# A change to a kernel

A Trainium2 kernel in raw Bass. Each change is traced through the code before it is run; then its result is given, and at the end why.

## The inputs

From the reference program:

~~~python
kernel_name = 'mk_decoder_preln_d1_seqx_r4_3f988f'
~~~

The reference program's inputs, by name, type and shape:

~~~text
x: float32 [4, 512, 512]
ctx_1024: float32 [4, 512, 256]
L0_attn_Wq: float32 [512, 512]
L0_attn_Wk: float32 [512, 512]
L0_attn_Wv: float32 [512, 512]
L0_attn_Wo: float32 [512, 512]
L0_xattn_Wq: float32 [128, 256]
L0_xattn_bq: float32 [128]
L0_xattn_Wk: float32 [128, 256]
L0_xattn_bk: float32 [128]
L0_ffn_gate_W_packed: int32 [4096, 256]
L0_ffn_gate_scales: float32 [4096, 16]
L0_ffn_up_W_packed: int32 [4096, 256]
L0_ffn_up_scales: float32 [4096, 16]
L0_ffn_down_W_packed: int32 [512, 2048]
L0_ffn_down_scales: float32 [512, 128]
~~~

## The kernel

This version passes the check below. Parts that the changes do not touch are left out, as marked.

~~~python
from contextlib import ExitStack
import numpy as np
import concourse.bass as bass
from concourse import mybir
F32 = mybir.dt.float32
F16 = mybir.dt.float16
I32 = mybir.dt.int32
U32 = mybir.dt.uint32
I16 = mybir.dt.int16
U8 = mybir.dt.uint8
ALU = mybir.AluOpType
ACT = mybir.ActivationFunctionType
AX = mybir.AxisListType
RMAX = bass.bass_isa.ReduceOp.max
P = 128
B, T, D = 4, 512, 512
HEADS, DH = 16, 32
C, DX = 256, 128
F = 4096
QBLOCK = 32
TT = T // P
KT = D // P
HG = HEADS // 4
UNITS = HG * TT
NB = F // 256
HALF = 768
EPS = 1e-5
XS = 2.0 ** 11
QS = 2.0 ** -18
# ... lines 30 to 36 left out
class Steps:
    def __init__(self, eng, sem, base, per):
        self.eng, self.sem, self.base, self.per, self.k = eng, sem, base, per, 0
    def mark(self, ins):
        ins.then_inc(self.sem, 1)
        self.k += 1
    def settle(self):
        self.eng.wait_ge(self.sem, self.base + self.k)
    def end(self):
        assert self.k == self.per, (self.k, self.per)
def decoder_layer(nc, x, ctx_1024, Wq, Wk, Wv, Wo, xWq, xbq, xWk, xbk, gate_p, gate_s, up_p, up_s, down_p, down_s, out):
    with ExitStack() as ctx:
        def sem(name):
            return ctx.enter_context(nc.semaphore(name))
        def psum(name, shape, dt):
            return ctx.enter_context(nc.psum_tensor(name, shape, dt))
        def keep(name, shape, dt):
# ... lines 54 to 59 stand in the diff
        fac = keep("fac", [P, 7], F32)
        ifac = keep("ifac", [P, 7], F32)
        col = keep("col", [P, 12], F32)
        C_EXP, C_NEXP, C_O, C_G, C_I, C_OUT, C_SG, C_SU, C_SD = (col[:, i:i + 1] for i in range(9))
        tmpc = keep("tmpc", [P, 4], F32)
        first = ExitStack()
        def sb(name, shape, dt):
            return first.enter_context(nc.sbuf_tensor(name, shape, dt))
        stack = sb("stack", [P, 2, HEADS, T], F16)
        w_raw = stack[:].rearrange("p a h t -> p (a h t)").bitcast(F32).rearrange("p (w k n) -> p w k n", w=4, k=KT)
        w_split = sb("w_split", [P, 2, 4, KT, D], F16)
        xn = sb("xn", [P, TT, D], F32)
        xt = sb("xt", [P, 2, KT, T], F16)
        qk = sb("qk", [P, 4, 2, T], F16)
        V = sb("V", [P, TT, D], F32)
        v_tail = sb("v_tail", [P, 2, D], F32)
        prob = sb("prob", [P, 2, 4, T], F32)
        prob_t = sb("prob_t", [P, 2, 4, T], F32)
        o_t = sb("o_t", [P, 2, HG, T], F16)
        att_t = sb("att_t", [P, 2, KT, T], F16)
        c_in = sb("c_in", [P, TT, C], F32)
        c_t = prob_t[:, 0, 0:2, :]
        qk_x = prob_t[:, 1, 0:2, :]
        e_p = prob[:, 0, :, :]
# ... lines 84 to 89 stand in the diff
        ones = V[:].rearrange("p t d -> p (t d)")[:, 0:5 * P]
        o_raw = o_t[:].rearrange("p a h t -> p (a h t)").bitcast(F32)
        gs_in = o_raw[:, 0:1024].rearrange("p (i n k) -> p i n k", i=2, k=D // QBLOCK)
        ds_in = o_raw[:, 1024:1536].rearrange("p (t k) -> p t k", t=KT)
        gu_st = [prob[0:16].rearrange("p a j t -> p (a j t)"), prob_t[0:16].rearrange("p a j t -> p (a j t)")]
        d_st = v_tail[:, 0]
        most = sb("most", [P, 7], F32)
        most_all = sb("most_all", [P, 7], F32)
        expo = sb("expo", [P, 2, 7], I32)
        pk_in = sb("pk_in", [P, 6, C], I32)
        pk_16 = sb("pk_16", [P, 6, C], F16)
        pk_t = sb("pk_t", [P, 2, HALF], I16)
        st6 = sb("st6", [P, TT, 6], F32)
        mv = sb("mv", [P, TT, 2], F32)
        var = sb("var", [P, TT], F32)
        rs = sb("rs", [P, 2, TT], F32)
# ... lines 106 to 113 stand in the diff
        first.close()
        second = ExitStack()
        def sb2(name, shape, dt):
            return second.enter_context(nc.sbuf_tensor(name, shape, dt))
        ring = sb2("ring", [P, 2, 8, 2, HALF], F16)
        xf = sb2("xf", [P, 2, 2, KT, T], F16)
        pk_in2 = sb2("pk_in2", [P, 2, HALF], I16)
        sc_in = sb2("sc_in", [P, 2, HALF], F32)
        bits = sb2("bits", [P, 2, HALF // 2], U32)
        codes = sb2("codes", [P, 2, HALF // 2], U32)
        w_full = sb2("w_full", [P, 2, HALF], F32)
        g_sb = sb2("g_sb", [P, 2, T], F32)
# ... lines 126 to 132 left out
        ld_w, ld_s, ld_x0, ld_x, ld_small = (sem(n) for n in ("ld_w", "ld_s", "ld_x0", "ld_x", "ld_small"))
        ld_ctx, ld_pk = sem("ld_ctx"), sem("ld_pk")
        const_ones, const_done = sem("const_ones"), sem("const_done")
        most_done, all_done, fac_step = sem("most_done"), sem("all_done"), sem("fac_step")
        w_hi, w_lo = sem("w_hi"), sem("w_lo")
        st_full, st_out, st_stored = sem("st_full"), sem("st_out"), sem("st_stored")
        xw_full, xw_done = sem("xw_full"), sem("xw_done")
        ln_step = [sem(f"ln{i}_step") for i in range(3)]
        ln_done = [sem(f"ln{i}_done") for i in range(3)]
        spread_full = [sem(f"spread{i}_full") for i in range(3)]
        spread_hi = [sem(f"spread{i}_hi") for i in range(3)]
        spread_lo = [sem(f"spread{i}_lo") for i in range(3)]
# ... lines 145 to 152 stand in the diff
            sem(n) for n in ("en_full", "en_max", "en_exp", "en_step", "att_full", "att_hi", "att_lo"))
        pk_conv, pk_full, pk_out0, pk_out1, pk_stored = (sem(n) for n in ("pk_conv", "pk_full", "pk_out0", "pk_out1", "pk_stored"))
        xf_stored = sem("xf_stored")
        in_pk, in_xf = [sem("in_pk0"), sem("in_pk1")], [sem("in_xf0"), sem("in_xf1")]
        dq_step, dq_full, dq_hi, dq_lo = (sem(n) for n in ("dq_step", "dq_full", "dq_hi", "dq_lo"))
        g_full, u_full, g_out, sq_out, cube_out, th_out = (sem(n) for n in ("g_full", "u_full", "g_out", "sq_out", "cube_out", "th_out"))
        gel_out, int_out, hid_hi, hid_lo, down_done, acc_full, acc_out = (
# ... lines 160 to 167 stand in the diff
            eng.sem_inc(passed, 1)
        def walk(body):
            def run(eng):
                with eng.Fori(0, B - 1) as n:
                    body(n, False)
                body(B - 1, True)
            return run
# ... lines 175 to 180 stand in the diff
            for i, src in enumerate((gate_s, up_s)):
                sp.dma_start(gs_in[:, i].rearrange("p (n r) k -> p n (r k)", r=2),
                             src.rearrange("(n p r) k -> p n (r k)", p=P, r=2)).then_inc(ld_s, 16)
            sp.dma_start(ds_in[:], down_s.rearrange("(t p) k -> p t k", p=P)).then_inc(ld_s, 16)
            for i, (w, bv) in enumerate(((xWq, xbq), (xWk, xbk))):
                sp.dma_start(xw[:, i], w).then_inc(ld_small, 16)
                sp.dma_start(xb[:, i:i + 1], bv.rearrange("(p a) -> p a", a=1)).then_inc(ld_small, 16)
            for b in range(1, B):
                sp.dma_start(X[:, b * TT:(b + 1) * TT, :], x[b].rearrange("(t p) d -> p t d", p=P)).then_inc(ld_x, 16)
            def load_ctx(n):
                if not isinstance(n, int) or n > 0:
                    sp.wait_ge(ct_full, n * 2)
# ... lines 193 to 206 stand in the diff
                for kk in range(2):
                    hb, piece = (0, kk) if i == 0 else (kk, 2 * (1 - kk))
                    dst = scale_t.rearrange("(n a) k c -> k n a c", a=2)[:, :, hb, 256 * piece:256 * piece + 256]
                    sp.dma_start(dst, gu_st[i][8 * kk:8 * kk + 8, :].rearrange("k (n c) -> k n c", n=NB)).then_inc(st_stored, 16)
            sp.wait_ge(st_out, 17)
# ... lines 212 to 241 stand in the diff
                sp.dma_start(pk_in2[:, slot], packed_t[bass.ds(hb, 1)].rearrange("a p c -> p (a c)")).then_inc(in_pk[ready], 16)
                rows = scale_t[bass.ds(hb, 1)]
                sp.dma_start(sc_in[:, slot], bass.AP(rows.tensor, rows.offset, [[HALF, 8], [0, 16], [1, HALF]])).then_inc(in_pk[ready], 16)
            def load_xf(b, slot, ready):
                sp.dma_start(xf[:, slot].rearrange("p a k t -> p (a k t)"),
                             xf_dram[bass.ds(b, 1)].rearrange("a p c -> p (a c)")).then_inc(in_xf[ready], 16)
            load_xf(0, 0, 0)
            for hb in range(4):
                if hb >= 2:
                    sp.wait_ge(dq_full, hb - 1)
                load_half(hb, hb % 2, hb % 2)
            def mlp_loads(i2, odd, dequant, nxt):
# ... lines 254 to 274 left out
            sp.wait_ge(out_stored, 16 * B)
        @block.gpsimd
        def _(pool):
            nc.gpsimd.memset(ones[:], 1.0).then_inc(const_ones, 1)
            pool.wait_ge(const_ones, 1)
            nc.gpsimd.affine_select(out=mask[:], in_=ones[:], compare_op=ALU.is_ge, fill=0.0, base=3 * P,
                                    pattern=[[-1, 5 * P]], channel_multiplier=1).then_inc(const_done, 1)
            nc.gpsimd.affine_select(out=ident[:], in_=ones[:, 0:P], compare_op=ALU.is_equal, fill=0.0, base=0,
# ... lines 283 to 288 stand in the diff
                pool.wait_ge(v_out, n * TT + TT)
                nc.gpsimd.tensor_tensor(v_tail[:, 1], V[:, 2], V[:, 3], ALU.add).then_inc(vt_step, 1)
                pool.wait_ge(vt_step, n * 2 + 1)
                nc.gpsimd.tensor_tensor(v_tail[:, 0], v_tail[:, 1], V[:, 1], ALU.add).then_inc(vt_step, 1)
# ... lines 293 to 307 stand in the diff
            def three(o, lhs, rhs, first, stop):
                pe.matmul(o, lhs(0), rhs(0), start=first, stop=False)
                pe.matmul(o, lhs(0), rhs(1), start=False, stop=False)
                return pe.matmul(o, lhs(1), rhs(0), start=False, stop=stop)
            def spread(st, n, banks):
                for k in range(KT):
                    for t in range(TT):
                        if st < 2:
                            src = xn[:, t, P * k:P * k + P]
                        else:
                            src = xn[:, t, 256 * (k // 2) + k % 2:256 * (k // 2) + 256:2]
                        mm = pe.transpose(bank[banks + k][:, P * t:P * t + P], src, ident[:])
                    mm.then_inc(spread_full[st], 1)
            def qkv(n):
                pe.wait_ge(spread_lo[0], n * KT + KT)
                for g in range(12):
                    bk = bank[g % 4]
                    if g >= 4:
                        pe.wait_ge(qk_lo, n * 8 + min(g - 3, 8))
                    for k in range(KT):
                        if g < 8:
                            w, c = g % 2, g // 2
                            mm = three(bk[:], lambda a: w_split[:, a, w, k, P * c:P * c + P], lambda a: xt[:, a, k, :], k == 0, k == KT - 1)
                        else:
# ... lines 332 to 381 stand in the diff
                    mm.then_inc(wo_full, 1)
            def mix(n):
                pe.wait_ge(spread_lo[1], n * KT + KT)
                pe.wait_ge(att_lo, n * KT + KT)
                for t in range(TT):
                    for k in range(KT):
                        mm = three(bank[t][:], lambda a: xt[:, a, k, P * t:P * t + P], lambda a: att_t[:, a, k, :], k == 0, k == KT - 1)
                    mm.then_inc(mix_full, 1)
            def context(n):
                pe.wait_ge(ld_ctx, n * 16 + 16)
                for cc in range(2):
                    for t in range(TT):
                        mm = pe.transpose(bank[4 + cc][:, P * t:P * t + P], c_in[:, t, P * cc:P * cc + P], ident[:])
                    mm.then_inc(ct_full, 1)
                pe.wait_ge(ct_done, n * 2 + 2)
                for i in range(2):
                    for cc in range(2):
                        mm = pe.matmul(bank[6 + i][:], xw_t[:, cc, i, :], c_t[:, cc, :], start=(cc == 0), stop=(cc == 1))
                    mm.then_inc(qkx_full, 1)
# ... lines 401 to 403 left out
                pe.wait_ge(en_step, n * 5 + 5)
                for k in range(KT):
# ... lines 406 to 427 stand in the diff
                    if i > 0:
                        pe.wait_ge(st_out, q + 1)
                    for e in range(4):
                        mm = pe.transpose(bank[q][0:16, P * e:P * e + P], gs_in[:, i, 4 * q + e, :], ident[:])
                    mm.then_inc(st_full, 1)
            pe.wait_ge(st_out, 9)
            for t in range(KT):
                mm = pe.transpose(bank[0][:, P * t:P * t + P], ds_in[:, t, :], ident[:])
            mm.then_inc(st_full, 1)
            pe.wait_ge(ld_small, 64)
            pe.wait_ge(st_out, 10)
            for cc in range(2):
                for i in range(2):
                    mm = pe.transpose(bank[1][:, 256 * cc + P * i:256 * cc + P * i + P], xw[:, i, P * cc:P * cc + P], ident[:])
            mm.then_inc(xw_full, 1)
# ... lines 443 to 447 left out
            qkv(0)
            pe.wait_ge(v_out, TT)
# ... lines 450 to 466 stand in the diff
                    qkv(n + 1)
                    pe.wait_ge(v_out, (n + 2) * TT)
# ... lines 469 to 471 left out
                if not last:
                    pe.wait_ge(x2_done, n * TT + TT)
                    context(n + 1)
                    pe.wait_ge(en_exp, (n + 2) * TT)
# ... lines 476 to 486 stand in the diff
                g4 = 4 * ((it // 4) % 2)
                nbl, r = s // 2, s % 2
# ... lines 489 to 492 left out
                for which in range(2):
                    done = (g_full, u_full)[which]
                    bk = bank[2 * (s % 2) + which]
                    if not (isinstance(it, int) and it == 0 and s < 2):
                        pe.wait_ge((sq_out, int_out)[which], 4 * it + s - 1)
                    for k in range(KT):
# ... lines 499 to 508 left out
                        mm = three(bk[:], w, lambda a: xf[:, par, a, k, :], k == 0, k == KT - 1)
                    mm.then_inc(done, 1)
            def down(it, par, s):
# ... lines 512 to 521 left out
                for t in range(TT):
                    mm = three(bank[4 + t][:], lambda a: hid[:, s % 2, a, P * t:P * t + P], w, s == 0, s == 3)
# ... lines 524 to 540 left out
        def _(act):
            def spread_heads(st, n, banks):
                for k in range(KT):
                    act.wait_ge(spread_full[st], n * KT + k + 1)
                    nc.scalar.activation(xt[:, 0, k, :], bank[banks + k][:], ACT.Copy, scale=XS).then_inc(spread_hi[st], 1)
            def qkv_heads(n):
                for g in range(12):
# ... lines 548 to 575 stand in the diff
                    nc.scalar.copy(c_t[:, cc, :], bank[4 + cc][:]).then_inc(ct_done, 1)
                for i in range(2):
                    act.wait_ge(qkx_full, n * 2 + i + 1)
                    nc.scalar.activation(qk_x[:, i, :], bank[6 + i][:], ACT.Identity, bias=xb[:, i:i + 1]).then_inc(qkx_done, 1)
                for m in range(TT):
                    act.wait_ge(en_max, n * TT + m + 1)
                    nc.scalar.activation(e_p[:, m, :], bank[m][:], ACT.Exp, bias=x_nm[:, m:m + 1],
                                         accum_out=x_den[:, m:m + 1]).then_inc(en_exp, 1)
                for k in range(KT):
                    act.wait_ge(att_full, n * KT + k + 1)
                    nc.scalar.copy(att_t[:, 0, k, :], bank[4 + k][:]).then_inc(att_hi, 1)
# ... lines 587 to 590 left out
            for i in range(2):
                for q in range(8):
                    act.wait_ge(st_full, 8 * i + q + 1)
                    nc.scalar.activation(gu_st[i][:, 512 * q:512 * q + 512], bank[q][0:16, :], ACT.Copy,
                                         scale=(C_SG, C_SU)[i][0:16]).then_inc(st_out, 1)
# ... lines 596 to 598 left out
            nc.scalar.copy(xw_t[:].rearrange("p a b c -> p (a b c)"), bank[1][:]).then_inc(xw_done, 1)
# ... lines 600 to 602 left out
            act.wait_ge(st_stored, 16 * (4 + NB))
            context(0)
            def body(n, last):
# ... lines 606 to 608 left out
                    exp(n, 0, j)
                for u in range(UNITS):
# ... lines 611 to 639 stand in the diff
                nc.scalar.copy(ring[:, 0, slot] if isinstance(slot, int) else ring[:, 0, bass.ds(slot, 1)].rearrange("p a b c -> p (a b) c"),
                               w_full[:]).then_inc(dq_hi, 1)
            def gate(it, s):
                q = s % 2
                step = 4 * it + s
                early = isinstance(it, int) and it == 0 and s < 2
# ... lines 646 to 648 left out
                nc.scalar.activation(g_sb[:, q], bank[2 * q][:], ACT.Copy, scale=C_G).then_inc(g_out, 1)
                if not early:
                    act.wait_ge(cube_out, step - 1)
                nc.scalar.activation(sq[:, q], bank[2 * q][:], ACT.Square, scale=C_G).then_inc(sq_out, 1)
                act.wait_ge(cube_out, step + 1)
                nc.scalar.activation(th[:, q], cube[:, q], ACT.Tanh, scale=GELU_A * GELU_B).then_inc(th_out, 1)
                act.wait_ge(int_out, step + 1)
                if not early:
                    act.wait_ge(down_done, step - 1)
                nc.scalar.copy(hid[:, q, 0], inter[:, q]).then_inc(hid_hi, 1)
            def iteration(it, deq, nxt):
                for s in range(4):
                    if s < 3:
                        gate(it, s + 1)
# ... lines 663 to 670 stand in the diff
            gate(0, 0)
            iteration(0, True, True)
# ... lines 673 to 678 left out
        def _(dve):
            def norm(st, n):
                steps = Steps(dve, ln_step[st], n * LN_STEPS, LN_STEPS)
                tile = lambda t: X[:, t, :] if isinstance(t, int) else X[:, bass.ds(t, 1), :].rearrange("p a d -> p (a d)")
# ... lines 683 to 705 left out
            def spread_tails(st, n, banks):
                for k in range(KT):
                    dve.wait_ge(spread_hi[st], n * KT + k + 1)
                    nc.vector.scalar_tensor_tensor(xt[:, 1, k, :], bank[banks + k][:], XS, xt[:, 0, k, :],
                                                   ALU.mult, ALU.subtract).then_inc(spread_lo[st], 1)
            def qkv_tails(n):
                for g in range(8):
                    dve.wait_ge(qk_hi, n * 8 + g + 1)
                    nc.vector.scalar_tensor_tensor(qk[:, g % 4, 1, :], bank[g % 4][:], QS, qk[:, g % 4, 0, :],
# ... lines 715 to 753 stand in the diff
                    at = n * TT + t
                    xv = X[:, at, :] if isinstance(at, int) else X[:, bass.ds(at, 1), :].rearrange("p a d -> p (a d)")
                    nc.vector.scalar_tensor_tensor(xv, bank[banks + t][:], factor, xv, ALU.mult, ALU.add).then_inc(done, 1)
                alone(dve, done, n * TT + TT)
            def context(n):
# ... lines 759 to 762 left out
                nc.vector.reciprocal(x_rden[:], x_den[:]).then_inc(en_step, 1)
                dve.wait_ge(en_step, n * 5 + 1)
                for m in range(TT):
                    nc.vector.tensor_scalar(e_p[:, m, :], e_p[:, m, :], x_rden[:, m:m + 1], AS, ALU.mult, ALU.mult).then_inc(en_step, 1)
# ... lines 767 to 812 left out
            steps.mark(nc.vector.tensor_tensor(C_OUT, tmpc[:, 0:1], r(SD), ALU.mult))
            steps.settle()
            steps.end()
            for w in range(4):
                dve.wait_ge(w_hi, w + 1)
                nc.vector.scalar_tensor_tensor(w_split[:, 1, w], w_raw[:, w], fac[:, w:w + 1], w_split[:, 0, w],
                                               ALU.mult, ALU.subtract).then_inc(w_lo, 1)
            spread_tails(0, 0, 0)
            dve.wait_ge(w_lo, 4)
# ... lines 822 to 828 stand in the diff
                    norm(0, n + 1)
                for j in range(4):
                    row_max(n, 0, j)
                    if j > 0:
                        shift(n, 0, j - 1)
# ... lines 834 to 861 stand in the diff
                residual(n, wo_full, 4, C_O, x1_done)
                norm(1, n)
                if not last:
                    qkv_tails(n + 1)
                spread_tails(1, n, 4)
                residual(n, mix_full, 0, 1.0 / (XS * AS), x2_done)
                norm(2, n)
# ... lines 869 to 882 stand in the diff
                dve.wait_ge(in_pk[par], 32 * (hb // 2) + 32)
                words = pk_in2[:, par].bitcast(U32)
# ... lines 885 to 969 left out
~~~

## The check

Each version is built for the chip and then run in the instruction-level simulator with its race detector on. The run must end, and the outputs must be finite and agree with the reference within bounds. A version can fail by a data race, a semaphore race, a deadlock, NaN or inf, wrong values, a read of memory that it has not written, or a refusal by the build. The simulator fills memory that was never written with NaN and refuses most reads of bytes that still belong to an earlier tile. The race detector takes semaphore waits and drains, with what follows from them, as order. Queue order serves between TensorE's matmuls and transposes, except in the row-tile case below; on another engine it does not order a compute instruction's write after an earlier compute instruction's read, whatever the distance. It also counts as data races, when nothing orders them, two engines on one PSUM bank and 32-partition quadrant, reads included; two matmuls from different row tiles of one tiling mode into one bank and quadrant; and two Pool instructions in which different Q7 cores both read or both write the same 16 partitions, the cores being counted from each operand's start partition. A wait on an engine's compute instruction covers its earlier compute instructions. Most reads of SBUF or PSUM bytes last written under another tensor's name are refused, padding included.

## Change 1, to the kernel above

~~~diff
--- before.py
+++ after.py
@@ -54,6 +54,7 @@
             return ctx.enter_context(nc.sbuf_tensor(name, shape, dt))
         packed_t = nc.dram_tensor("packed_t", (2 * NB, P, HALF), I16, kind="Internal").ap()
         scale_t = nc.dram_tensor("scale_t", (2 * NB, 8, HALF), F32, kind="Internal").ap()
+        qk_dram = nc.dram_tensor("qk_dram", (2, 2, D, T), F16, kind="Internal").ap()
         xf_dram = nc.dram_tensor("xf_dram", (B, P, 2 * KT * T), F16, kind="Internal").ap()
         bank = [psum(f"bank{i}", [P, 512], F32) for i in range(8)]
         X = keep("X", [P, B * TT, D], F32)
@@ -84,6 +85,9 @@
         xw = sb("xw", [P, 2, C], F32)
         xw_t = sb("xw_t", [P, 2, 2, DX], F32)
         xb = sb("xb", [P, 2], F32)
+        o_sum = sb("o_sum", [P, T], F32)
+        r_den = sb("r_den", [P, 2, P], F32)
+        counts = sb("counts", [P, 3, 32], F32)
         mask = sb("mask", [P, 5 * P], F32)
         ident = sb("ident", [P, P], F32)
         ident16 = sb("ident16", [P, P], F16)
@@ -106,8 +110,6 @@
         rsi = sb("rsi", [P, TT], I32)
         mx = sb("mx", [P, 2, 4], F32)
         nmx = sb("nmx", [P, 2, 4], F32)
-        den = sb("den", [P, 2, 4], F32)
-        rden = sb("rden", [P, 2, 4], F32)
         x_nm = sb("x_nm", [P, 4], F32)
         x_den = sb("x_den", [P, 4], F32)
         x_rden = sb("x_rden", [P, 4], F32)
@@ -145,8 +147,8 @@
         qkv_full, qk_hi, qk_lo, v_out, vt_step = (sem(n) for n in ("qkv_full", "qk_hi", "qk_lo", "v_out", "vt_step"))
         stacked = [sem(f"stacked{i}") for i in range(4)]
         s_full, max_done, shift_done, exp_done = (sem(n) for n in ("s_full", "max_done", "shift_done", "exp_done"))
-        den_step, norm_done, t_full = sem("den_step"), sem("norm_done"), sem("t_full")
-        pt_act, pt_dve, av_done, o_hi, o_lo = (sem(n) for n in ("pt_act", "pt_dve", "av_done", "o_hi", "o_lo"))
+        qk_in, t_full = [sem(f"qk_in{i}") for i in range(4)], sem("t_full")
+        pt_act, pt_dve, av_done, o_step, o_hi, o_lo = (sem(n) for n in ("pt_act", "pt_dve", "av_done", "o_step", "o_hi", "o_lo"))
         wo_full, x1_done, mix_full, x2_done = (sem(n) for n in ("wo_full", "x1_done", "mix_full", "x2_done"))
         ct_full, ct_done, qkx_full, qkx_done = (sem(n) for n in ("ct_full", "ct_done", "qkx_full", "qkx_done"))
         en_full, en_max, en_exp, en_step, att_full, att_hi, att_lo = (
@@ -160,8 +162,7 @@
             sem(n) for n in ("gel_out", "int_out", "hid_hi", "hid_lo", "down_done", "acc_full", "acc_out"))
         out_stored, passed = sem("out_stored"), sem("passed")
         LN_STEPS = 4 + 4 + 3 + 9
-        DEN_STEPS = {0: 2, 1: 2, 2: 1, 3: 1}
-        UNIT_DEN = [sum(DEN_STEPS[v % TT] for v in range(u)) for u in range(UNITS + 1)]
+        ROWS = 4 * UNITS
         wide = [min(T, (i + 2) * P) for i in range(TT)]
         def alone(eng, sem, value):
             eng.wait_ge(sem, value)
@@ -175,6 +176,7 @@
         block = ctx.enter_context(nc.Block())
         @block.sync
         def _(sp):
+            sp.sem_inc(xf_stored, 16)
             sp.dma_start(X[:, 0:TT, :], x[0].rearrange("(t p) d -> p t d", p=P)).then_inc(ld_x0, 16)
             for w, src in enumerate((Wq, Wk, Wv, Wo)):
                 sp.dma_start(w_raw[:, w], src.rearrange("(k p) n -> p k n", p=P)).then_inc(ld_w, 16)
@@ -193,14 +195,20 @@
                 sp.dma_start(c_in[:], ctx_1024[n].rearrange("(t p) c -> p t c", p=P) if isinstance(n, int)
                              else ctx_1024[bass.ds(n, 1)].rearrange("a (t p) c -> p (a t) c", p=P)).then_inc(ld_ctx, 16)
             def stack_heads(n):
+                def fetch(g):
+                    c, which = g // 2, g % 2
+                    sp.wait_ge(qk_in[g % 4], n * 32 + 16 * (g // 4) + 16)
+                    for part in range(4):
+                        hl = part % 2 if which == 0 else part // 2
+                        sp.dma_start(stack[32 * part:32 * part + 32, which, 4 * c:4 * c + 4, :],
+                                     qk_dram[which, hl, P * c:P * c + P, :].rearrange("(j d) t -> d j t", d=DH)).then_inc(stacked[g % 4], 16)
                 for g in range(2 * HG):
                     c, which = g // 2, g % 2
                     sp.wait_ge(qk_lo, n * 2 * HG + g + 1)
-                    for j in range(4):
-                        for part in range(4):
-                            hl = part % 2 if which == 0 else part // 2
-                            sp.dma_start(stack[32 * part:32 * part + 32, which, 4 * c + j, :],
-                                         qk[32 * j:32 * j + 32, g % 4, hl, :]).then_inc(stacked[g % 4], 16)
+                    sp.dma_start(qk_dram[which, :, P * c:P * c + P, :].rearrange("a p t -> p a t"), qk[:, g % 4]).then_inc(qk_in[g % 4], 16)
+                    if g > 0:
+                        fetch(g - 1)
+                fetch(2 * HG - 1)
             load_ctx(0)
             for i in range(2):
                 sp.wait_ge(st_out, 8 * (i + 1))
@@ -212,30 +220,34 @@
             for nb in range(NB):
                 sp.dma_start(scale_t[2 * nb + 1, :, 256:768], d_st[8 * nb:8 * nb + 8, :]).then_inc(st_stored, 16)
             stack_heads(0)
+            def load_packed(nb):
+                for i, src in enumerate((gate_p, up_p)):
+                    rows = src.rearrange("(n p r) w -> n p r w", p=P, r=2)
+                    sp.dma_start(pk_in[:, 2 * i:2 * i + 2, :], rows[bass.ds(nb, 1)].rearrange("a p r w -> p (a r) w")).then_inc(ld_pk, 16)
+                cols = down_p.rearrange("(t p) (n w) -> n p t w", p=P, w=P)
+                sp.dma_start(pk_in[:, 4:6, :].rearrange("p a (b w) -> p (a b) w", w=P),
+                             cols[bass.ds(nb, 1)].rearrange("a p t w -> p (a t) w")).then_inc(ld_pk, 16)
             def body(n, last):
-                if not last:
-                    load_ctx(n + 1)
-                    stack_heads(n + 1)
+                first_nb = n * (NB // B)
+                load_packed(first_nb)
                 for r in range(NB // B):
-                    nb = n * (NB // B) + r
-                    if r > 0 or not isinstance(n, int) or n > 0:
-                        pass
-                    sp.wait_ge(pk_conv, nb)
-                    for i, src in enumerate((gate_p, up_p)):
-                        rows = src.rearrange("(n p r) w -> n p r w", p=P, r=2)
-                        sp.dma_start(pk_in[:, 2 * i:2 * i + 2, :], rows[bass.ds(nb, 1)].rearrange("a p r w -> p (a r) w")).then_inc(ld_pk, 16)
-                    cols = down_p.rearrange("(t p) (n w) -> n p t w", p=P, w=P)
-                    sp.dma_start(pk_in[:, 4:6, :].rearrange("p a (b w) -> p (a b) w", w=P),
-                                 cols[bass.ds(nb, 1)].rearrange("a p t w -> p (a t) w")).then_inc(ld_pk, 16)
+                    nb = first_nb + r
+                    if r + 1 < NB // B:
+                        sp.wait_ge(pk_conv, nb + 1)
+                        load_packed(nb + 1)
                     sp.wait_ge(pk_out0, nb + 1)
                     sp.dma_start(packed_t[bass.ds(2 * nb, 1)].rearrange("a p c -> p (a c)"), pk_t[:, 0]).then_inc(pk_stored, 16)
                     sp.wait_ge(pk_out1, nb + 1)
                     sp.dma_start(packed_t[bass.ds(2 * nb + 1, 1)].rearrange("a p c -> p (a c)"), pk_t[:, 1]).then_inc(pk_stored, 16)
+                sp.wait_ge(pk_stored, 32 * (first_nb + NB // B))
+                if not last:
+                    load_ctx(n + 1)
+                    stack_heads(n + 1)
                 sp.wait_ge(spread_lo[2], (n + 1) * KT)
                 sp.dma_start(xf_dram[bass.ds(n, 1)].rearrange("a p c -> p (a c)"),
                              xt[:].rearrange("p a k t -> p (a k t)")).then_inc(xf_stored, 16)
             walk(body)(sp)
-            sp.wait_ge(xf_stored, 16 * B)
+            sp.wait_ge(xf_stored, 16 * B + 16)
             sp.wait_ge(pk_stored, 16 * 2 * NB)
             sp.wait_ge(st_stored, 16 * (4 + NB))
             def load_half(hb, slot, ready):
@@ -283,6 +295,8 @@
                                     pattern=[[-1, P]], channel_multiplier=1).then_inc(const_done, 1)
             nc.gpsimd.affine_select(out=ident16[:], in_=ones[:, 0:P], compare_op=ALU.is_equal, fill=0.0, base=0,
                                     pattern=[[-1, P]], channel_multiplier=1).then_inc(const_done, 1)
+            for i in range(3):
+                nc.gpsimd.memset(counts[:, i, :], 1.0 + i).then_inc(const_done, 1)
             pool.wait_ge(most_done, 7)
             nc.gpsimd.partition_all_reduce(most_all[:], most[:], P, RMAX).then_inc(all_done, 1)
             def value_sums(n):
@@ -293,15 +307,16 @@
             pool.wait_ge(st_stored, 16 * (4 + NB))
             value_sums(0)
             def body(n, last):
-                if not last:
-                    value_sums(n + 1)
                 for r in range(NB // B):
                     nb = n * (NB // B) + r
-                    pool.wait_ge(ld_pk, (nb + 1) * 48)
-                    alone(pool, pk_full, 2 * nb)
+                    if r > 0:
+                        pool.wait_ge(pk_full, 2 * nb)
+                    alone(pool, ld_pk, (nb + 1) * 48)
                     nc.gpsimd.tensor_copy(pk_16[:].rearrange("p a w -> p (a w)"),
                                           pk_in[:].rearrange("p a w -> p (a w)").bitcast(U8)
                                           .rearrange("p (c four) -> p c four", four=4)[:, :, 0]).then_inc(pk_conv, 1)
+                if not last:
+                    value_sums(n + 1)
             walk(body)(pool)
         @block.tensor
         def _(pe):
@@ -332,50 +347,55 @@
                             s = g - 8
                             mm = three(bk[:], lambda a: xt[:, a, k, P * s:P * s + P], lambda a: w_split[:, a, 2, k, :], k == 0, k == KT - 1)
                     mm.then_inc(qkv_full, 1)
-            def scores(n, u):
+            def scores(n, u, j):
                 hg, i = u // TT, u % TT
-                if i == 0:
+                if i == 0 and j == 0:
                     for g in (2 * hg, 2 * hg + 1):
-                        pe.wait_ge(stacked[g % 4], n * 512 + 256 * (g // 4) + 256)
-                for j in range(4):
-                    if u > 0:
-                        pe.wait_ge(exp_done, n * 4 * UNITS + 4 * (u - 1) + j + 1)
-                    h = 4 * hg + j
-                    pe.matmul(bank[j][:, 0:wide[i]], stack[:, 0, h, P * i:P * i + P], stack[:, 1, h, 0:wide[i]],
-                              start=True, stop=True).then_inc(s_full, 1)
-            def turn(n, u):
+                        pe.wait_ge(stacked[g % 4], n * 128 + 64 * (g // 4) + 64)
+                if u > 0:
+                    pe.wait_ge(exp_done, n * ROWS + 4 * (u - 1) + j + 1)
+                h = 4 * hg + j
+                pe.matmul(bank[j][:, 0:wide[i]], stack[:, 0, h, P * i:P * i + P], stack[:, 1, h, 0:wide[i]],
+                          start=True, stop=True).then_inc(s_full, 1)
+            def turn(n, u, j):
                 i = u % TT
-                for j in range(4):
-                    pe.wait_ge(norm_done, n * 4 * UNITS + 4 * u + j + 1)
-                    if j < 2 and u == 0:
-                        pass
-                    elif j == 1:
-                        pe.wait_ge(pt_dve, n * UNITS + u)
-                    elif j == 0:
+                pe.wait_ge(exp_done, n * ROWS + 4 * u + j + 1)
+                if j >= 2:
+                    pe.wait_ge(pt_act, n * 3 * UNITS + 3 * u + j - 1)
+                elif u > 0:
+                    if j == 0:
                         pe.wait_ge(pt_act, n * 3 * UNITS + 3 * u)
                     else:
-                        pe.wait_ge(pt_act, n * 3 * UNITS + 3 * u + j - 1)
-                    for k in range(wide[i] // P):
-                        mm = pe.transpose(bank[4 + j % 2][:, P * k:P * k + P], prob[:, u % 2, j, P * k:P * k + P], ident[:])
-                    mm.then_inc(t_full, 1)
+                        pe.wait_ge(pt_dve, n * UNITS + u)
+                    if i == 0:
+                        pe.wait_ge((pk_out0, pk_out1)[j], n * (NB // B) + u // TT)
+                for k in range(wide[i] // P):
+                    mm = pe.transpose(bank[4 + j % 2][:, P * k:P * k + P], prob[:, u % 2, j, P * k:P * k + P], ident[:])
+                mm.then_inc(t_full, 1)
             def values(n, u):
                 hg, i = u // TT, u % TT
                 pe.wait_ge(pt_act, n * 3 * UNITS + 3 * u + 3)
                 pe.wait_ge(pt_dve, n * UNITS + u + 1)
                 if u == 0:
                     pe.wait_ge(vt_step, n * 2 + 2)
-                if i == 0 and hg >= 2:
-                    pe.wait_ge(o_lo, n * HG + hg - 1)
+                if u >= 2:
+                    pe.wait_ge(o_step, n * 2 * UNITS + 2 * u - 2)
                 blocks = wide[i] // P
-                for k in range(blocks):
-                    v = v_tail[:, i, :] if i < 2 and k == blocks - 1 else V[:, k, :]
-                    for j in range(4):
-                        h = 4 * hg + j
-                        mm = pe.matmul(bank[6 + hg % 2][32 * j:32 * j + 32, P * i:P * i + P], v[:, DH * h:DH * h + DH],
-                                       prob_t[:, u % 2, j, P * k:P * k + P], start=(k == 0), stop=(k == blocks - 1))
+                out_bank = bank[6 + u % 2]
+                for what in range(2):
+                    for k in range(blocks):
+                        beyond = k == blocks - 1 and i < TT - 1
+                        v = v_tail[:, i, :] if beyond and i < 2 else V[:, k, :]
+                        for j in range(4):
+                            h = 4 * hg + j
+                            lhs = v[:, DH * h:DH * h + DH] if what == 0 else counts[:, TT - 2 - i if beyond else 0, :]
+                            mm = pe.matmul(out_bank[32 * j:32 * j + 32, P * what:P * what + P], lhs,
+                                           prob_t[:, u % 2, j, P * k:P * k + P], start=(k == 0), stop=(k == blocks - 1))
                 mm.then_inc(av_done, 1)
             def out_proj(n):
                 pe.wait_ge(o_lo, n * HG + HG)
+                pe.wait_ge(pk_out0, (n + 1) * (NB // B))
+                pe.wait_ge(pk_out1, (n + 1) * (NB // B))
                 for t in range(TT):
                     for k in range(KT):
                         mm = three(bank[4 + t][:], lambda a: o_t[:, a, k, P * t:P * t + P], lambda a: w_split[:, a, 3, k, :], k == 0, k == KT - 1)
@@ -406,22 +426,22 @@
                     for m in range(TT):
                         mm = pe.transpose(bank[4 + k][:, P * m:P * m + P], e_p[:, m, P * k:P * k + P], ident[:])
                     mm.then_inc(att_full, 1)
-            def repack(n):
-                for r in range(NB // B):
-                    nb = n * (NB // B) + r
-                    pe.wait_ge(pk_conv, nb + 1)
-                    for half in range(2):
-                        use = 2 * r + half
-                        if use >= 4:
-                            pe.wait_ge((pk_out0, pk_out1)[half], nb - 1)
-                        bk = bank[use % 4][:].bitcast(F16)
-                        tiles = [[(0, 0), (1, 0)], [(0, 1), (1, 1)], [(2, 0), (3, 0)]] if half == 0 else \
-                                [[(2, 1), (3, 1)], [(4, 0), (4, 1)], [(5, 0), (5, 1)]]
-                        for q in range(3):
-                            for e, (a, w) in enumerate(tiles[q]):
-                                mm = pe.transpose(bk[:, 256 * q + P * e:256 * q + P * e + P], pk_16[:, a, P * w:P * w + P], ident16[:])
-                        mm.then_inc(pk_full, 1)
-            pe.wait_ge(const_done, 3)
+            def repack(n, r):
+                nb = n * (NB // B) + r
+                pe.wait_ge(pk_conv, nb + 1)
+                for half in range(2):
+                    if half == 0:
+                        pe.wait_ge(pt_act, n * 3 * UNITS + 3 * (TT * r + 3) + 3)
+                    else:
+                        pe.wait_ge(pt_dve, n * UNITS + TT * r + 4)
+                    bk = bank[4 + half][:].bitcast(F16)
+                    tiles = [[(0, 0), (1, 0)], [(0, 1), (1, 1)], [(2, 0), (3, 0)]] if half == 0 else \
+                            [[(2, 1), (3, 1)], [(4, 0), (4, 1)], [(5, 0), (5, 1)]]
+                    for q in range(3):
+                        for e, (a, w) in enumerate(tiles[q]):
+                            mm = pe.transpose(bk[:, 256 * q + P * e:256 * q + P * e + P], pk_16[:, a, P * w:P * w + P], ident16[:])
+                    mm.then_inc(pk_full, 1)
+            pe.wait_ge(const_done, 6)
             pe.wait_ge(ld_s, 48)
             for i in range(2):
                 for q in range(8):
@@ -450,17 +470,21 @@
             context(0)
             def body(n, last):
                 pe.wait_ge(att_lo, n * KT + KT)
-                scores(n, 0)
+                for j in range(4):
+                    scores(n, 0, j)
                 for u in range(UNITS):
-                    if u + 1 < UNITS:
-                        scores(n, u + 1)
-                    if u > 0:
-                        values(n, u - 1)
-                    turn(n, u)
+                    for j in range(4):
+                        if u + 1 < UNITS:
+                            scores(n, u + 1, j)
+                        if j == 2 and u > 0:
+                            values(n, u - 1)
+                        turn(n, u, j)
+                    if u % TT == TT - 1:
+                        repack(n, u // TT)
                 values(n, UNITS - 1)
                 if not last:
                     pe.wait_ge(ln_done[0], n + 2)
-                    pe.wait_ge(exp_done, (n + 1) * 4 * UNITS)
+                    pe.wait_ge(exp_done, (n + 1) * ROWS)
                     spread(0, n + 1, 0)
                 out_proj(n)
                 if not last:
@@ -476,11 +500,8 @@
                     pe.wait_ge(att_lo, (n + 2) * KT)
                 else:
                     pe.wait_ge(x2_done, n * TT + TT)
-                repack(n)
                 pe.wait_ge(ln_done[2], n + 1)
                 spread(2, n, 4)
-                pe.wait_ge(pk_out0, (n + 1) * (NB // B))
-                pe.wait_ge(pk_out1, (n + 1) * (NB // B))
                 pe.wait_ge(spread_lo[2], (n + 1) * KT)
             walk(body)(pe)
             def gate_up(it, par, s):
@@ -548,28 +569,34 @@
                     act.wait_ge(qkv_full, n * 12 + g + 1)
                     if g < 8:
                         if g >= 4:
-                            act.wait_ge(stacked[g % 4], n * 512 + 256)
+                            act.wait_ge(qk_in[g % 4], n * 32 + 16)
                         elif not isinstance(n, int) or n > 0:
-                            act.wait_ge(stacked[g % 4], n * 512)
+                            act.wait_ge(qk_in[g % 4], n * 32)
                         nc.scalar.activation(qk[:, g % 4, 0, :], bank[g % 4][:], ACT.Copy, scale=QS).then_inc(qk_hi, 1)
                     else:
                         nc.scalar.copy(V[:, g - 8, :], bank[g % 4][:]).then_inc(v_out, 1)
             def exp(n, u, j):
                 i = u % TT
-                act.wait_ge(shift_done, n * 4 * UNITS + 4 * u + j + 1)
+                act.wait_ge(shift_done, n * ROWS + 4 * u + j + 1)
                 if u >= 2:
-                    act.wait_ge(t_full, n * 4 * UNITS + 4 * (u - 2) + j + 1)
-                nc.scalar.activation(prob[:, u % 2, j, 0:wide[i]], bank[j][:, 0:wide[i]], ACT.Exp, bias=nmx[:, u % 2, j:j + 1],
-                                     scale=C_EXP, accum_out=den[:, u % 2, j:j + 1]).then_inc(exp_done, 1)
+                    act.wait_ge(t_full, n * ROWS + 4 * (u - 2) + j + 1)
+                nc.scalar.activation(prob[:, u % 2, j, 0:wide[i]], bank[j][:, 0:wide[i]], ACT.Exp,
+                                     bias=nmx[:, u % 2, j:j + 1]).then_inc(exp_done, 1)
             def turned(n, u, j):
                 i = u % TT
-                act.wait_ge(t_full, n * 4 * UNITS + 4 * u + j + 1)
+                act.wait_ge(t_full, n * ROWS + 4 * u + j + 1)
                 if u >= 2:
                     act.wait_ge(av_done, n * UNITS + u - 1)
                 nc.scalar.copy(prob_t[:, u % 2, j, 0:wide[i]], bank[4 + j % 2][:, 0:wide[i]]).then_inc(pt_act, 1)
             def out_head(n, hg):
-                act.wait_ge(av_done, n * UNITS + 4 * hg + 4)
-                nc.scalar.activation(o_t[:, 0, hg, :], bank[6 + hg % 2][:], ACT.Copy, scale=QS).then_inc(o_hi, 1)
+                act.wait_ge(o_step, n * 2 * UNITS + 8 * hg + 8)
+                nc.scalar.copy(o_t[:, 0, hg, :], o_sum[:]).then_inc(o_hi, 1)
+            def repacked(n, r):
+                nb = n * (NB // B) + r
+                act.wait_ge(pk_full, 2 * nb + 1)
+                if r > 0:
+                    act.wait_ge(pk_stored, 32 * nb)
+                nc.scalar.copy(pk_t[:, 0], bank[4][:].bitcast(F16)[:, 0:HALF]).then_inc(pk_out0, 1)
             def context(n):
                 for cc in range(2):
                     act.wait_ge(ct_full, n * 2 + cc + 1)
@@ -611,29 +638,25 @@
                     for j in range(4):
                         if u + 1 < UNITS:
                             exp(n, u + 1, j)
-                        if j > 0:
-                            turned(n, u, j - 1)
-                    if u > 0 and u % 4 == 0:
-                        out_head(n, u // 4 - 1)
+                        if j < 3:
+                            turned(n, u, j)
+                    if u % TT == TT - 1:
+                        repacked(n, u // TT)
+                    if u % TT == 1 and u > TT:
+                        out_head(n, u // TT - 1)
                 out_head(n, HG - 1)
                 if not last:
-                    if not isinstance(n, int) or n > 0:
-                        act.wait_ge(xf_stored, n * 16)
+                    act.wait_ge(xf_stored, n * 16 + 16)
                     spread_heads(0, n + 1, 0)
                     qkv_heads(n + 1)
-                elif B > 1:
-                    act.wait_ge(xf_stored, n * 16)
+                else:
+                    act.wait_ge(xf_stored, n * 16 + 16)
                 spread_heads(1, n, 4)
                 if not last:
                     context(n + 1)
-                for r in range(NB // B):
-                    nb = n * (NB // B) + r
-                    act.wait_ge(pk_full, 2 * nb + 1)
-                    act.wait_ge(pk_stored, 32 * nb)
-                    nc.scalar.copy(pk_t[:, 0], bank[2 * r % 4][:].bitcast(F16)[:, 0:HALF]).then_inc(pk_out0, 1)
                 spread_heads(2, n, 4)
             walk(body)(act)
-            act.wait_ge(xf_stored, 16 * B)
+            act.wait_ge(xf_stored, 16 * B + 16)
             act.wait_ge(pk_stored, 16 * 2 * NB)
             def dequant(hb, slot):
                 act.wait_ge(dq_full, hb + 1)
@@ -663,8 +686,8 @@
                     elif nxt:
                         gate(it + 1, 0)
                     if s == 0 and deq:
-                        if not isinstance(it, int) or it >= 4:
-                            act.wait_ge(down_done, 4 * (it // 4) * 4)
+                        if not isinstance(it, int) or it > 0:
+                            act.wait_ge(down_done, 4 * it)
                         dequant(it + 4, (it + 4) % 8)
             for hb in range(4):
                 dequant(hb, hb)
@@ -715,39 +738,39 @@
                                                    ALU.mult, ALU.subtract).then_inc(qk_lo, 1)
             def row_max(n, u, j):
                 i = u % TT
-                alone(dve, s_full, n * 4 * UNITS + 4 * u + j + 1)
+                alone(dve, s_full, n * ROWS + 4 * u + j + 1)
                 nc.vector.tensor_tensor_reduce(out=bank[j][:, 0:wide[i]], in0=bank[j][:, 0:wide[i]],
-                                               in1=mask[:, P * (3 - i):P * (3 - i) + wide[i]], scale=1.0,
+                                               in1=mask[:, P * (3 - i):P * (3 - i) + wide[i]], scale=C_EXP,
                                                scalar=0.0 if i < TT - 1 else NEG, op0=ALU.mult, op1=ALU.max,
                                                accum_out=mx[:, u % 2, j:j + 1]).then_inc(max_done, 1)
             def shift(n, u, j):
-                dve.wait_ge(max_done, n * 4 * UNITS + 4 * u + j + 1)
-                nc.vector.tensor_scalar(nmx[:, u % 2, j:j + 1], mx[:, u % 2, j:j + 1], C_NEXP, None, ALU.mult).then_inc(shift_done, 1)
-            def recip(n, u):
-                i = u % TT
-                base = n * UNIT_DEN[UNITS] + UNIT_DEN[u]
-                dve.wait_ge(exp_done, n * 4 * UNITS + 4 * u + 4)
-                beyond = T - wide[i]
-                if DEN_STEPS[i] == 2:
-                    nc.vector.scalar_tensor_tensor(den[:, u % 2, :], prob[:, u % 2, :, wide[i] - 1], float(beyond), den[:, u % 2, :],
-                                                   ALU.mult, ALU.add).then_inc(den_step, 1)
-                    dve.wait_ge(den_step, base + 1)
-                nc.vector.reciprocal(rden[:, u % 2, :], den[:, u % 2, :]).then_inc(den_step, 1)
-                dve.wait_ge(den_step, base + DEN_STEPS[i])
-            def normalise(n, u, j):
-                w = wide[u % TT]
-                nc.vector.tensor_scalar(prob[:, u % 2, j, 0:w], prob[:, u % 2, j, 0:w], rden[:, u % 2, j:j + 1], None,
-                                        ALU.mult).then_inc(norm_done, 1)
+                dve.wait_ge(max_done, n * ROWS + 4 * u + j + 1)
+                nc.vector.tensor_scalar(nmx[:, u % 2, j:j + 1], mx[:, u % 2, j:j + 1], -1.0, None, ALU.mult).then_inc(shift_done, 1)
             def turned(n, u):
                 i = u % TT
-                dve.wait_ge(t_full, n * 4 * UNITS + 4 * u + 4)
+                dve.wait_ge(t_full, n * ROWS + 4 * u + 4)
                 if u >= 2:
                     dve.wait_ge(av_done, n * UNITS + u - 1)
                 nc.vector.tensor_copy(prob_t[:, u % 2, 3, 0:wide[i]], bank[5][:, 0:wide[i]]).then_inc(pt_dve, 1)
+            def divide(n, u):
+                hg, i = u // TT, u % TT
+                dve.wait_ge(av_done, n * UNITS + u + 1)
+                nc.vector.reciprocal(r_den[:, u % 2, :], bank[6 + u % 2][:, P:2 * P]).then_inc(o_step, 1)
+                if i == 0 and hg > 0:
+                    dve.wait_ge(o_hi, n * HG + hg)
+                    dve.wait_ge(o_lo, n * HG + hg)
+                dve.wait_ge(o_step, n * 2 * UNITS + 2 * u + 1)
+                nc.vector.scalar_tensor_tensor(o_sum[:, P * i:P * i + P], bank[6 + u % 2][:, 0:P], QS, r_den[:, u % 2, :],
+                                               ALU.mult, ALU.mult).then_inc(o_step, 1)
             def out_tail(n, hg):
                 dve.wait_ge(o_hi, n * HG + hg + 1)
-                nc.vector.scalar_tensor_tensor(o_t[:, 1, hg, :], bank[6 + hg % 2][:], QS, o_t[:, 0, hg, :],
-                                               ALU.mult, ALU.subtract).then_inc(o_lo, 1)
+                nc.vector.tensor_tensor(o_t[:, 1, hg, :], o_sum[:], o_t[:, 0, hg, :], ALU.subtract).then_inc(o_lo, 1)
+            def repacked(n, r):
+                nb = n * (NB // B) + r
+                dve.wait_ge(pk_full, 2 * nb + 2)
+                if r > 0:
+                    dve.wait_ge(pk_stored, 32 * nb)
+                nc.vector.tensor_copy(pk_t[:, 1], bank[5][:].bitcast(F16)[:, 0:HALF]).then_inc(pk_out1, 1)
             def residual(n, full, banks, factor, done):
                 for t in range(TT):
                     dve.wait_ge(full, n * TT + t + 1)
@@ -822,7 +845,7 @@
             qkv_tails(0)
             context(0)
             context_tails(0)
-            dve.wait_ge(const_done, 3)
+            dve.wait_ge(const_done, 6)
             dve.wait_ge(ld_x, 16 * (B - 1))
             def body(n, last):
                 if not last:
@@ -834,28 +857,25 @@
                 shift(n, 0, 3)
                 for u in range(UNITS):
                     nxt = u + 1 < UNITS
-                    if u > 0:
-                        turned(n, u - 1)
-                    if nxt:
-                        row_max(n, u + 1, 0)
-                        row_max(n, u + 1, 1)
-                        shift(n, u + 1, 0)
-                    recip(n, u)
-                    normalise(n, u, 0)
-                    normalise(n, u, 1)
-                    if nxt:
-                        row_max(n, u + 1, 2)
-                        shift(n, u + 1, 1)
-                    normalise(n, u, 2)
-                    if nxt:
-                        row_max(n, u + 1, 3)
-                        shift(n, u + 1, 2)
-                    normalise(n, u, 3)
+                    for j in range(4):
+                        if u > 0 and j == 0:
+                            turned(n, u - 1)
+                            if u % TT == 0:
+                                repacked(n, u // TT - 1)
+                        if nxt:
+                            row_max(n, u + 1, j)
+                            if j > 0:
+                                shift(n, u + 1, j - 1)
+                        if j == 1 and u % TT == 2 and u > TT:
+                            out_tail(n, u // TT - 1)
+                        if u > 1 and j == 2:
+                            divide(n, u - 2)
                     if nxt:
                         shift(n, u + 1, 3)
-                    if u > 0 and u % 4 == 0:
-                        out_tail(n, u // 4 - 1)
                 turned(n, UNITS - 1)
+                repacked(n, HG - 1)
+                divide(n, UNITS - 2)
+                divide(n, UNITS - 1)
                 out_tail(n, HG - 1)
                 if not last:
                     spread_tails(0, n + 1, 0)
@@ -869,14 +889,9 @@
                 if not last:
                     context(n + 1)
                     context_tails(n + 1)
-                for r in range(NB // B):
-                    nb = n * (NB // B) + r
-                    dve.wait_ge(pk_full, 2 * nb + 2)
-                    dve.wait_ge(pk_stored, 32 * nb)
-                    nc.vector.tensor_copy(pk_t[:, 1], bank[(2 * r + 1) % 4][:].bitcast(F16)[:, 0:HALF]).then_inc(pk_out1, 1)
                 spread_tails(2, n, 4)
             walk(body)(dve)
-            dve.wait_ge(xf_stored, 16 * B)
+            dve.wait_ge(xf_stored, 16 * B + 16)
             dve.wait_ge(pk_stored, 16 * 2 * NB)
             def dequant(hb, slot, par):
                 steps = Steps(dve, dq_step, hb * 6, 6)
~~~

### Trace

1. Hunks in order.
- `qk_dram` is added in DRAM; `o_sum`, `r_den` and `counts` are added in SBUF; `den`/`rden` go.
- Semaphores: `qk_in` (4) and `o_step` are added, `den_step`/`norm_done` are dropped.
- SP: `xf_stored` gets a first `sem_inc` of 16. `stack_heads` goes through `qk_dram`, with 4 fetch DMAs per g in place of 16. Packed loads are moved ahead.
- Pool: three memsets of `counts`; waits reordered; `value_sums` later.
- PE: `scores`/`turn` per j; `values` also forms denominators, in banks 6/7 by u parity; `repack` in banks 4/5 after every fourth unit.
- ACT: the `qk` gate moves from `stacked` to `qk_in`; `exp` loses scale and accumulator; `repacked` and `out_head` change.
- DVE: `row_max` scales; `divide` replaces `recip`/`normalise`; `repacked` moves.
- The MLP `down_done` wait becomes `4 * it`.

2. `qk_dram` contents. The store writes `qk_dram[which, :, P*c:P*c+P, :]` from `qk[:, g % 4]`, [128,2,512] on both sides. `fetch` reads `"(j d) t -> d j t"`, [32,4,512], into `stack[32*part.., which, 4c:4c+4, :]`. Row 128c+32j+d is head 4c+j, as before. Is the store landed before the fetch? `sp.wait_ge(qk_in[g % 4], n * 32 + 16 * (g // 4) + 16)`: for n=0, g=0 it is 16, for g=4 it is 32, each the full count. Store g+4 needs ACT's write of `qk[:, g % 4]`, which waits for `qk_in` 16, so the two stores on one `qk_in` do not overlap. This closes for `qk` and `qk_in`.

3. `stacked` counts. Each fetch adds 4 × 16 = 64; g and g+4 share `stacked[g % 4]`, 128 per n. `scores` waits for `n * 128 + 64 * (g // 4) + 64`: 64 for g=0..3, 128 for g=4..7. Can g+4's increments arrive while g's are incomplete?
- Before, ACT at g>=4 executed `act.wait_ge(stacked[g % 4], n * 512 + 256)`, so `qk` for g+4, and hence its fetches, could not exist until all of g's fetches had landed.
- Now ACT executes `act.wait_ge(qk_in[g % 4], n * 32 + 16)`, which covers the store only.
- SP for n=0: store 0, store 1, fetch(0), store 2, fetch(1), store 3, fetch(2), store 4, fetch(3), store 5, fetch(4). Between fetch(0) and fetch(4) SP waits only on `qk_lo` and `qk_in`, never on `stacked`.
- Does PE close it? `qkv(0)` runs all twelve groups before `scores`, waiting on `qk_lo`; its first `stacked` wait is later. It does not hold fetch(4).

So fetch(0)'s and fetch(4)'s DMAs, eight increments of 16, can be in flight on `stacked[0]` together. PE's wait for 64 can be met by, say, 48 from fetch(0) and 16 from fetch(4). The Trainium skill's DMA page says completion is not FIFO per issuing engine, and that two DMAs in flight sharing a semaphore let a wait pass before the earlier one has landed. The same holds for g=1,5, 2,6 and 3,7.

4. Does a later wait order it before the next n? `scores` at hg=2 waits for 128 on `stacked[0]`, a full count, so n+1 starts clean; only the 64 waits are loose. A PE read of `stack[:, 0, 0:4, :]` after such a pass also has no order against fetch(0)'s write.

5. `xf_stored`. `sp.sem_inc(xf_stored, 16)` is the sequencer's own; ACT waits for `n * 16 + 16`. At n=0 that is 16, and the first DMA follows `spread_lo[2]`, which follows ACT's wait; at n=3 it is 64, the three DMAs plus 16. Closed by that chain.

6. Packed loads. `load_packed(nb + 1)` follows `pk_conv` nb+1, after Pool's wait on `ld_pk` 48(nb+1), so `ld_pk` has one generation in flight. `pk_t` at r=0 has no `pk_stored` wait, but SP waits `32 * (first_nb + NB // B)` before `stack_heads(n + 1)`, and PE reaches the next `repack` only through `stacked`. That order holds.

7. Banks 4/5. `repack` waits `pt_act` 3(4r+3)+3 and `pt_dve` 4r+4, the last copies of unit 4r+3. At the next unit `turn` waits for `(pk_out0, pk_out1)[j]`; `out_proj` waits for both at 4(n+1). Engines stay apart there.

8. Banks 6/7 and `divide`. `values(u)` waits `o_step` 2u-2 for u>=2, i.e. `divide(u-2)` complete (u=2: 2; u=15: 28). The second `start` clears bits after the first group has finished, so its sums remain. `r_den[:, u % 2]` is rewritten after `av_done` u+1, itself behind that wait. Denominator weights: i=0 takes `counts` index 2 (3.0, three blocks), i=1 index 1 (2.0), i=2 index 0 (1.0), matching `v_tail` and `V[:, 3]`. `counts` is written before `const_done` 6, which PE and DVE await.

9. Progress. ACT's `out_head(0)` at u=5 needs `o_step` 8, from `divide(3)` in DVE's trip u=5, needing `values(3)` from PE's trip u=4. `out_tail(0)` at u=6, j=1 precedes `divide(4)` at j=2, which waits `o_lo` 1. DVE's `repacked` needs PE's `repack` after unit 4r+3, which needs `turned` just before it. No cycle appears. The MLP wait `4 * it` is already covered by `gate(it, 1)`, whose step 4it+1 waits `down_done` 4it.

10. Arithmetic. `row_max` multiplies by `C_EXP`, `shift` by -1.0, and `exp` uses no scale: the same exponent as before. Whether the builder takes an AP as that `scale` does not show in the printed lines.

11. Ranking. The only open fault is the `stacked` wait of 64, which increments of either g or g+4 can satisfy on every schedule, since the removed ACT gate was the only separation. The unordered `stack` read is its consequence, so the semaphore is expected to be reported first: a semaphore race is forecast.

Verdict before the run: it fails with a semaphore race (chance of passing: 10 in 100).

### Result

The version passed the check.

## Why change 1 passed

A near version deadlocked:

~~~text
DeadlockException: Deadlock detected!
simulate(): machine quiescent with 14 timeline(s) still parked — deadlock:
  Core 0: ACT waits for DVE, DVE waits for ACT.
  The program has branches, so an instruction said to be still to come may never run.
  Core 0: ACT is stuck at I-5962 (EventSemaphore, just before kernel.py:583): shift_done (Sem145) is 26 and must be >= 27. DVE I-7292 (TensorScalarPtr, kernel.py:748) adds 1 on each pass of its loop, and DVE is stuck in that loop at I-7530; 127 more instructions would add to it.
[cut]
~~~

From that version to this one:

~~~diff
--- before.py
+++ after.py
@@ -867,8 +867,8 @@
                             if j > 0:
                                 shift(n, u + 1, j - 1)
+                        if j == 1 and u % TT == 2 and u > TT:
+                            out_tail(n, u // TT - 1)
                         if u > 1 and j == 2:
                             divide(n, u - 2)
-                            if u % TT == 1 and u > TT:
-                                out_tail(n, u // TT - 1)
                     if nxt:
                         shift(n, u + 1, 3)
~~~

The place most open to a deadlock is `out_tail` in DVE's loop. It waits `o_hi`, which ACT raises in `out_head` at the end of its trip u=5, after `exp(6, j)` for all four j. Those need `shift_done` up to 4·6+4=28. The printed `if j == 1 and u % TT == 2 and u > TT:` puts `out_tail(0)` in DVE's trip u=6, after trip 5 has issued every `shift(6, j)`. It also stands before `divide(4)` at j=2, which waits `o_lo` 1. Both orders hold.

The near version called it in trip u=5, right after `divide(3)` at j=2. `shift(6, 2)` comes only at j=3. ACT's `exp(6, 2)` needs 4·6+2+1=27: the message's 26 and 27. DVE's own wait is not named, but of its waits between `shift(6, 1)` and `shift(6, 2)` only `out_tail`'s `o_hi` is raised by ACT. The rule, from the code: a wait must not precede, on its own queue, work its producer needs.

The `stacked` waits of 64 hold as well. `fetch(4)` follows `qk_in[0]` at 32, the completion of store 4, issued after `fetch(0)`. The check lets a wait on an engine's compute instruction cover its earlier compute instructions; that the wait on store 4 likewise covers SP's earlier `fetch(0)` is inferred from the pass. The Trainium skill's DMA page says each semaphore increment lands after every earlier write of its SDMA engine; with 128 and 32 as slowest dims, k is 16 for both.

On a chip. No chip run of this version is shown, and a pass in the simulator leaves that open.

The trace in hindsight. Step 3 went wrong: "SP waits only on `qk_lo` and `qk_in`, never on `stacked`" was taken to leave `fetch(0)` and `fetch(4)` in flight together. What store 4's completion implies was not checked. Its own list puts fetch(0) before store 4, and step 2 gives the wait for 32 on that store that stands before fetch(4). The page's warning that completion is not FIFO concerns a later DMA on fewer engines; here both use 16, so the strongly ordered increment covers fetch(0), its `stacked` increments included. Step 4's "only the 64 waits are loose", its unordered `stack` read and step 11's ranking fall with it.

Step 9 reached the right verdict on progress and placed `out_head`, `divide` and `out_tail` correctly. It did not set `shift(6, j)` against `exp(6, j)`, the pair that decides whether `out_tail` may stand there.

To carry over. When one semaphore serves successive DMA batches, check whether the later batch waits on a full-count DMA that the same engine issued after the earlier batch and that runs on all its SDMA engines. When a wait moves within an interleaved loop, list what its producer still needs from the same queue after that point.
